# A change to a kernel

A Trainium2 kernel in Tile for eight cores. Each change is traced through the code before it is run; then its result is given, and at the end why.

## The inputs

From the reference program:

~~~python
kernel_name = 'mk_xattn_seq_d1_seqx_r2_51e4e8'
~~~

The reference program's inputs, by name, type and shape, before any split over the cores:

~~~text
x: bfloat16 [4, 2048, 640]
ctx_768: bfloat16 [4, 154, 384]
L0_xattn_Wq: bfloat16 [640, 640]
L0_xattn_Wk: bfloat16 [384, 640]
L0_xattn_Wv: bfloat16 [384, 640]
L0_xattn_Wq_ca: bfloat16 [4, 640]
L0_xattn_Wk_ca: bfloat16 [384, 640]
L0_xattn_Wv_ca: bfloat16 [384, 640]
L0_xattn_Wout: bfloat16 [640, 640]
L0_xattn_b_out: bfloat16 [640]
~~~

## The kernel

This version passes the check below.

~~~python
import ml_dtypes
import numpy as np
from concourse import mybir, bass
from concourse.libnrt import PhysicalAddress, get_dma_mask_from_physical, logical_to_physical_core_id
BATCH = ("core_a", "core_b")
F32 = mybir.dt.float32
BF = mybir.dt.bfloat16
ALU = mybir.AluOpType
AX = mybir.AxisListType
ACTF = mybir.ActivationFunctionType
H, NH, D, SK, CAD, S = 640, 8, 80, 150, 384, 2048
SC = float(1.0 / np.sqrt(80.0))
CQ = 193
PAIRS = [(j, h) for j in range(5) for h in range(NH) if max(128 * j, D * h) < min(128 * j + 128, D * h + D)]
JH = [[h for (jj, h) in PAIRS if jj == j] for j in range(5)]
JOFF = [PAIRS.index((j, JH[j][0])) for j in range(5)]
def input_shard_spec():
    return {"x": (BATCH, None, None), "ctx_768": (BATCH, None, None)}
def _consts():
    p = np.arange(128)
    m = np.zeros((128, 5, 8), np.float32)
    for j in range(5):
        for h in range(8):
            v = 128 * j + p - D * h
            m[:, j, h] = (v >= 0) & (v < D)
    mask2 = np.stack([((p // 4) % 8) == h for h in range(8)], 1).astype(np.float32)
    sel = np.zeros((128, 128), np.float32)
    for t in range(4):
        sel[t] = (p % 4) == t
    cb = np.concatenate([np.eye(128, dtype=np.float32), sel, m.reshape(128, 40), mask2], 1).astype(ml_dtypes.bfloat16)
    idx = np.linspace(0, CAD - 1, S).astype(np.int64)
    e = np.zeros((2, 98, 1024), np.float32)
    for half in range(2):
        for t in range(1024):
            w = t // 512
            c = idx[1024 * half + t] - 191 * half - 95 * w
            e[half, c, t] = 1.0
    return cb, e.astype(ml_dtypes.bfloat16)
def kernel(tc, ins, outs):
    nc = tc.nc
    out = outs[0]
    x, ctx = ins["x"], ins["ctx_768"]
    W = {k: ins["L0_xattn_" + k][:] if k == "b_out" else ins["L0_xattn_" + k][:, :] for k in ("Wq", "Wk", "Wv", "Wq_ca", "Wk_ca", "Wv_ca", "Wout", "b_out")}
    cb, e = _consts()
    grp = np.repeat(np.eye(32, dtype=np.float32), 4, axis=0)
    id_d = nc.inline_tensor(np.concatenate([np.eye(128, dtype=np.float32), grp], 1), name="const_i")
    cb_d = nc.inline_tensor(cb, name="const_b")
    e_d = nc.inline_tensor(e, name="const_e")
    pid = nc.sync.partition_id()
    half = nc.sync.snap(pid % 2)
    big = tc.sbuf_pool(name="big", bufs=1)
    work = tc.sbuf_pool(name="work", bufs=2)
    psA = tc.psum_pool(name="psA", bufs=2)
    psB = tc.psum_pool(name="psB", bufs=3)
    psU = tc.psum_pool(name="psU", bufs=1)
    with big as bp, work as wp, psA as pa, psB as pb, psU as pu:
        T = lambda shape, dt, name: bp.tile(shape, dt, name=name)
        NT = 8
        y = [T([128, H], BF, f"y{i}") for i in range(NT)]
        EN = mybir.EngineType
        early = tc.sbuf_pool(name="early", bufs=1)
        ep = early.__enter__()
        T2 = lambda shape, dt, name: ep.tile(shape, dt, name=name)
        ctx1 = T2([128, CAD], BF, "ctx1")
        ctx2 = T2([26, CAD], BF, "ctx2")
        can = T2([4, CAD], BF, "can")
        wqca = T2([4, H], BF, "wqca")
        cbt = T([128, cb.shape[1]], BF, "cbt")
        et = T([98, 1024], BF, "et")
        xT = T2([128, 5, 1024], BF, "xT")
        wq = T2([128, 5, H], BF, "wq")
        wqT = T2([128, 5, H], BF, "wqT")
        wk = T2([128, 3, 320], BF, "wk")
        wv = T2([128, 3, 320], BF, "wv")
        wkca = T2([128, 3, H], BF, "wkca")
        wvca = T2([128, 3, 320], BF, "wvca")
        wo = T([128, 5, H], BF, "wo")
        xb = T([128, NT, H], BF, "xb")
        bb = T([128, H], BF, "bb")
        wz = T2([128, 512], BF, "wz")
        mine, far = half * 320, 320 - half * 320
        def wload(t, w):
            nc.sync.dma_start(out=t[:], in_=w.rearrange("(k p) f -> p k f", p=128))
        def wcols(t, w, c0, n0=0):
            nc.sync.dma_start(out=t[:, :, n0:n0 + 320], in_=w[:, bass.ds(c0, 320)].rearrange("(k p) f -> p k f", p=128))
        tok0 = [half * 1024, half * 1024 + 512]
        def xtload(g):
            nc.sync.dma_start_transpose(out=xT[:, :, 512 * g:512 * g + 512], in_=x[0, bass.ds(tok0[g], 512), :])
        manual = tc.manual_schedule(engines={EN.PE, EN.Activation, EN.DVE, EN.Pool, EN.SP})
        manual.__enter__()
        idf_t = T([128, 160], F32, "idf")
        idf = idf_t[:, 0:128]
        nc.scalar.dma_start(out=cbt[:], in_=cb_d[:, :])
        nc.scalar.dma_start(out=wqca[:], in_=W["Wq_ca"])
        nc.scalar.dma_start(out=can[:], in_=ctx[0, 150:154, :])
        xtload(0)
        nc.scalar.dma_start(out=ctx1[:], in_=ctx[0, 0:128, :])
        nc.scalar.dma_start(out=ctx2[:], in_=ctx[0, 128:154, :])
        wcols(wq, W["Wq"], mine)
        wcols(wq, W["Wq"], far, 320)
        halfv = nc.vector.snap(nc.vector.partition_id() % 2)
        xtload(1)
        nc.sync.dma_start_transpose(out=wqT[:], in_=W["Wq"])
        wload(wkca, W["Wk_ca"])
        wcols(wk, W["Wk"], mine)
        wcols(wvca, W["Wv_ca"], mine)
        wcols(wv, W["Wv"], mine)
        nc.sync.dma_start(out=et[:], in_=e_d[bass.ds(half, 1), :, :].squeeze(0))
        nc.sync.dma_start(out=idf_t[:], in_=id_d[:, :])
        mask1 = cbt[:, 256:296].rearrange("p (j h) -> p j h", h=8)
        mask2 = cbt[:, 296:304]
        idb = cbt[:, 0:128]
        sel = cbt[0:4, 128:256]
        bank = lambda dt=F32, nm="pb": pb.tile([128, 512 if dt == F32 else 1024], dt, name="pb")
        nc.vector.memset(wz[:], 0.0)
        dummy = wp.tile([128, 1], F32, name="dummy")
        nc.scalar.activation(dummy[:], wz[:, 0:1], ACTF.Exp)
        encT = T2([128, 3, 288], BF, "encT")
        caT = T2([128, 3, 160], BF, "caT")
        xbt = T2([128, 16, 8, 32], BF, "xbt")
        vz = T([128, 10, 160], BF, "vz")
        pp = [T([128, 8, 160], BF, f"pp{i}") for i in range(2)]
        nc.gpsimd.memset(encT[:, :, 144:160], 0.0)
        nc.gpsimd.memset(caT[:], 0.0)
        nc.gpsimd.memset(xbt[:, 0:8], 0.0)
        nc.gpsimd.memset(xbt[:, 0:8, :, 24:25], 1.0)
        nc.gpsimd.memset(vz[:, 0:5], 0.0)
        for t in pp:
            nc.gpsimd.memset(t[:, :, 150:160], 0.0)
        ps = bank()
        for i in range(5):
            nc.tensor.matmul(ps[:], wz[:, 0:128], wz[:], start=True, stop=True)
        ps = bank(BF)
        for j in range(5):
            nc.tensor.transpose(ps[:, 4 * j:4 * j + 4], wqca[:, 128 * j:128 * j + 128], idb[0:4, 0:4])
        wbd = T2([128, 5, 8, 4], BF, "wbd")
        nc.vector.tensor_tensor(
            wbd[:], ps[:, 0:20].rearrange("p (j t) -> p j t", t=4).unsqueeze(2).to_broadcast([128, 5, 8, 4]),
            mask1.unsqueeze(3).to_broadcast([128, 5, 8, 4]), ALU.mult)
        ps = bank()
        nc.tensor.matmul(ps[:, 0:CAD], sel, can[:], start=True, stop=True)
        psca = ps
        cabd = T2([128, 8, CQ], BF, "cabd")
        def cabuild(h0, h1):
            nc.vector.tensor_tensor(
                cabd[:, h0:h1], psca[:, bass.ds(halfv * 191, CQ)].unsqueeze(1).to_broadcast([128, h1 - h0, CQ]),
                mask2[:, h0:h1].unsqueeze(2).to_broadcast([128, h1 - h0, CQ]), ALU.mult)
        cabd2 = cabd[:].rearrange("p h c -> p (h c)")
        mu = T([128, 1], F32, "mu")
        fence = T([128, 2], BF, "fence")
        kp = T([128, 4, 128], BF, "kp")
        kraw = T2([128, 2, 128], F32, "kraw")
        kfar = T2([128, 2, 128], F32, "kfar")
        qT = T([128, 5, 1024], BF, "qT")
        pca = {}
        def enctr():
            ps = bank(BF)
            ps3 = ps[:, 0:480].rearrange("p (k c) -> p k c", c=160)
            for k in range(3):
                nc.tensor.transpose(ps3[:, k, 0:128], ctx1[:, 128 * k:128 * k + 128], idb)
                nc.tensor.transpose(ps3[:, k, 128:154], ctx2[:, 128 * k:128 * k + 128], idb[0:26, 0:26])
            nc.vector.tensor_copy(encT[:, :, 0:150], ps3[:, :, 0:150])
            nc.vector.tensor_copy(caT[:, :, 150:154], ps3[:, :, 150:154])
            nc.vector.tensor_copy(encT[:, :, 160:288], encT[:, :, 0:128])
        def kprime(g):
            ps = bank()
            for k in range(5):
                for q in range(4):
                    nc.tensor.matmul(ps[32 * q:32 * q + 32, 0:128], wbd[:, k].rearrange("p h t -> p (h t)"),
                                     xT[:, k, 512 * g + 128 * q:512 * g + 128 * q + 128],
                                     start=(k == 0), stop=(k == 4), skip_group_check=True)
            if g == 0:
                for k in range(5):
                    for q in range(4):
                        nc.tensor.matmul(ps[32 * q:32 * q + 32, 128:129], wbd[:, k].rearrange("p h t -> p (h t)"),
                                         xT[:, k, 0:1], start=False, stop=(k == 4), skip_group_check=True)
                nc.vector.tensor_scalar(kp[:, g, :], ps[:, 0:128], ps[:, 128:129], SC, op0=ALU.subtract, op1=ALU.mult)
                nc.vector.tensor_copy(mu[:], ps[:, 128:129])
            else:
                nc.vector.tensor_scalar(kp[:, g, :], ps[:, 0:128], mu[:], SC, op0=ALU.subtract, op1=ALU.mult)
            nc.vector.tensor_copy(kraw[:, g, :], ps[:, 0:128])
        def kprime_far():
            nc.vector.tensor_scalar(kp[:, 2:4, :], kfar[:], mu[:], SC, op0=ALU.subtract, op1=ALU.mult)
        def quad(g, hp):
            if hp == 0:
                pca[g] = ep.tile([128, 4, 8 * CQ], BF, name="pca", bufs=3)
            t = pca[g]
            ss = [pa.tile([128, 2, 512], F32, name="s") for _ in range(2)]
            for q in range(4):
                nc.tensor.matmul(ss[q // 2][:, q % 2, 0:2 * CQ], kp[32 * q:32 * q + 32, g, :],
                                 cabd2[32 * q:32 * q + 32, 2 * CQ * hp:2 * CQ * hp + 2 * CQ], start=True, stop=True)
            for a in range(2):
                nc.scalar.activation(t[:, 2 * a:2 * a + 2, 2 * CQ * hp:2 * CQ * hp + 2 * CQ], ss[a][:, :, 0:2 * CQ], ACTF.Exp)
        held = {}
        def qproj(g, m, eng=None, k0=0, k1=5):
            if k0 == 0:
                held[g, m] = bank()
            ps = held[g, m]
            for k in range(k0, k1):
                nc.tensor.matmul(ps[:], wq[:, k, 128 * m:128 * m + 128], xT[:, k, 512 * g:512 * g + 512],
                                 start=(k == 0), stop=(k == 4))
            if k1 < 5:
                return
            if eng is None:
                nc.vector.tensor_copy(qT[:, m, 512 * g:512 * g + 512], ps[:])
            else:
                nc.scalar.copy(qT[:, m, 512 * g:512 * g + 512], ps[:])
        u = pu.tile([128, 512], F32, name="u")
        def xbproj(g):
            for a in range(2):
                ps = bank()
                p4 = ps[:].rearrange("p (t h x) -> p t h x", t=2, h=8)
                for t in range(2):
                    kt = 4 * g + 2 * a + t
                    for j in range(5):
                        n = len(JH[j])
                        nc.tensor.matmul(p4[:, t, JH[j][0]:JH[j][0] + n, 0:24], xT[:, j, 128 * kt:128 * kt + 128],
                                         bbk[:, JOFF[j]:JOFF[j] + n, :],
                                         start=(t == 0 and j == 0), stop=(j == 4), skip_group_check=True)
                nc.vector.tensor_copy(xbt[:, 4 * g + 2 * a:4 * g + 2 * a + 2, :, 0:24], p4[:, :, :, 0:24])
        def capv(g):
            for q in range(4):
                kt = 4 * g + q
                for h in range(8):
                    r = 32 * (h % 4)
                    nc.tensor.matmul(u[r:r + 32, CQ * (h // 4):CQ * (h // 4) + CQ], xbt[:, kt, h, :],
                                     pca[g][:, q, CQ * h:CQ * h + CQ],
                                     start=(kt == 0 and h < 4), stop=(kt == 15), skip_group_check=True)
        qd = tc.dram_tile([H, 512], BF, name="qd")
        qh = T([80, 8, 1024], BF, "qh")
        kh = T([80, 8, SK], BF, "kh")
        kT = T2([128, 3, SK], BF, "kT")
        def qmap():
            nc.sync.dma_start(out=qd[:, :].rearrange("(j p) t -> p j t", p=128), in_=qT[:, :, 0:512])
            nc.sync.dma_start(out=qh[:, :, 0:512], in_=qd[:, :].rearrange("(h d) t -> d h t", d=80))
        def remap(dst, src, j, heads):
            for h in heads:
                lo, hi = max(128 * j, D * h), min(128 * j + 128, D * h + D)
                nc.sync.dma_start(out=dst(h)[lo - D * h:hi - D * h], in_=src(j)[lo - 128 * j:hi - 128 * j])
        def qmap1(j):
            remap(lambda h: qh[:, h, 512:1024], lambda j: qT[:, j, 512:1024], j, JH[j])
        def kproj():
            ps = bank()
            for j in range(3):
                m = 128 if j < 2 else 64
                for k in range(3):
                    nc.tensor.matmul(ps[0:m, SK * j:SK * j + SK], wk[:, k, 128 * j:128 * j + m], encT[:, k, 0:SK],
                                     start=(j == 0 and k == 0), stop=(k == 2), skip_group_check=True)
            nc.vector.tensor_scalar_mul(kT[:, 0:2, :].rearrange("p j c -> p (j c)"), ps[:, 0:2 * SK], SC)
            nc.vector.tensor_scalar_mul(kT[0:64, 2, :], ps[0:64, 2 * SK:3 * SK], SC)
            for j in range(3):
                remap(lambda h: kh[:, h, :], lambda j: kT[:, j, :], j, [h for h in JH[j] if h < 4])
        k2 = T([128, 5, 4], F32, "k2")
        k2d = T([128, 5, 3], F32, "k2d")
        k2b = T([128, 5, 8, 3], BF, "k2b")
        bbk = T([128, 12, 24], BF, "bbk")
        def k2proj():
            ps = bank()
            pk = ps[:, 0:20].rearrange("p (j t) -> p j t", t=4)
            for j in range(5):
                for k in range(3):
                    nc.tensor.matmul(pk[:, j, :], wkca[:, k, 128 * j:128 * j + 128], caT[:, k, 150:154],
                                     start=(j == 0 and k == 0), stop=(k == 2), skip_group_check=True)
            nc.vector.tensor_scalar_mul(k2[:], pk, SC)
            nc.vector.tensor_tensor(k2d[:], k2[:, :, 0:3], k2[:, :, 3:4].to_broadcast([128, 5, 3]), ALU.subtract)
            nc.vector.tensor_tensor(k2b[:], k2d[:].unsqueeze(2).to_broadcast([128, 5, 8, 3]),
                                    mask1.unsqueeze(3).to_broadcast([128, 5, 8, 3]), ALU.mult)
        def bproj():
            ps = bank()
            pbm = ps[:, 0:120].rearrange("p (j x) -> p j x", x=24)
            for jo in range(5):
                for j in range(5):
                    nc.tensor.matmul(pbm[:, jo, :], wqT[:, j, 128 * jo:128 * jo + 128], k2b[:, j].rearrange("p h t -> p (h t)"),
                                     start=(jo == 0 and j == 0), stop=(j == 4), skip_group_check=True)
            for j in range(5):
                n = len(JH[j])
                nc.vector.tensor_tensor(
                    bbk[:, JOFF[j]:JOFF[j] + n, :], pbm[:, j, :].unsqueeze(1).to_broadcast([128, n, 24]),
                    mask1[:, j, JH[j][0]:JH[j][0] + n].unsqueeze(2).to_broadcast([128, n, 24]), ALU.mult)
        VC = [sorted({(128 * c) // 160, (128 * c + 127) // 160}) for c in range(10)]
        def vproj(cs, eng):
            ps = bank()
            off, cps = 0, []
            for c in cs:
                n = 80 * len(VC[c])
                st = (128 * c) % 160
                h0 = VC[c][0]
                for k in range(3):
                    nc.tensor.matmul(ps[:, off:off + n], encT[:, k, st:st + 128], wv[:, k, 80 * h0:80 * h0 + n],
                                     start=(c == cs[0] and k == 0), stop=(k == 2), skip_group_check=True)
                split = 160 - st if st else 128
                for i, h in enumerate(VC[c]):
                    lo, hi = (0, min(split, 128)) if i == 0 else (split, 128)
                    r = lo
                    while r < hi:
                        step = min(hi - r, {0: 128, 32: 32, 64: 64, 96: 32}[r])
                        cps.append((r, step, c, 80 * i, off + 80 * i))
                        r += step
                off += n
            for r, step, c, o, po in cps:
                if eng == "act":
                    nc.scalar.copy(vz[r:r + step, c, o:o + 80], ps[r:r + step, po:po + 80])
                else:
                    nc.vector.tensor_copy(vz[r:r + step, c, o:o + 80], ps[r:r + step, po:po + 80])
        v2 = T([128, 4, 80], BF, "v2")
        def v2proj():
            ps = bank()
            for k in range(3):
                nc.tensor.matmul(ps[:, 0:320], caT[:, k, 26:154], wvca[:, k, :], start=(k == 0), stop=(k == 2))
            nc.vector.tensor_copy(v2[96:128].rearrange("p h d -> p (h d)"), ps[96:128, 0:320])
        def v2place():
            for h in range(4):
                c, r = divmod(160 * h + 150, 128)
                nc.sync.dma_start(out=vz[r:r + 4, c, 0:80], in_=v2[124:128, h, :])
        def warm(n):
            ps = bank()
            for i in range(n):
                nc.tensor.matmul(ps[:], wz[:, 0:128], wz[:], start=True, stop=True)
        p2e = T([128, NT, 8, 4], F32, "p2e")
        s4 = T([98, 2, 8, 4], F32, "s4")
        nc.vector.memset(s4[:], 0.0)
        def expand(w):
            ps = bank()
            for i in range(4):
                nc.tensor.matmul(ps[:, 32 * i:32 * i + 32], et[:, 512 * w + 128 * i:512 * w + 128 * i + 128], p2[:, w, :],
                                 start=(i == 0), stop=True, skip_group_check=True)
            p3 = ps[:, 0:128].rearrange("p (i x) -> p i x", x=32)
            for a in range(2):
                o = halfv * 16 if a == 0 else 16 - halfv * 16
                nc.vector.tensor_copy(p2e[:, 4 * w:4 * w + 4, 4 * a:4 * a + 4, :].rearrange("p i h t -> p i (h t)"), p3[:, :, bass.ds(o, 16)])
        st = {}
        def score(i, a, now=True):
            tk = slice(128 * i, 128 * i + 128)
            if a == 0:
                st[i] = dict(nm=wp.tile([128, 8], F32, name="nm"), l=wp.tile([128, 8], F32, name="l"), rl=wp.tile([128, 8], F32, name="rl"),
                             PT=wp.tile([128, 10, 128], BF, name="PT"), O=wp.tile([128, 8, 80], BF, name="O"), OT=wp.tile([128, 5, 128], BF, name="OT"))
            nm, l = st[i]["nm"], st[i]["l"]
            s = pa.tile([128, 2, 512], F32, name="s")
            for k in range(4):
                nc.tensor.matmul(s[:, k // 2, SK * (k % 2):SK * (k % 2) + SK], qh[:, 4 * a + k, tk], kh[:, 4 * a + k, :],
                                 start=(k % 2 == 0), stop=(k % 2 == 1), skip_group_check=True)
            st[i][a] = s
            if now:
                rowmax(i, a)
        def rowmax(i, a):
            nc.vector.tensor_reduce(st[i]["nm"][:, 4 * a:4 * a + 4], st[i][a][:, :, 0:300].rearrange("p b (h k) -> p b h k", k=SK),
                                    AX.X, ALU.max, negate=True)
        def expo(i, a):
            P, nm, l, s = pp[i % 2], st[i]["nm"], st[i]["l"], st[i][a]
            for k in range(4):
                h = 4 * a + k
                nc.scalar.activation(P[:, h, 0:SK], s[:, k // 2, SK * (k % 2):SK * (k % 2) + SK], ACTF.Exp,
                                     bias=nm[:, h:h + 1], accum_out=l[:, h:h + 1])
        def pca_(i, a):
            P, l = pp[i % 2], st[i]["l"]
            hs = slice(4 * a, 4 * a + 4)
            nc.gpsimd.tensor_tensor(P[:, hs, 150:154], p2e[:, i, hs, :], l[:, hs].unsqueeze(2).to_broadcast([128, 4, 4]), ALU.mult)
        def xbadd(i):
            nc.gpsimd.tensor_tensor(xb[:, i, :], xb[:, i, :], bb[:], ALU.add)
        def ptr(i, a):
            PT = st[i]["PT"]
            Pf = pp[i % 2][:].rearrange("p h k -> p (h k)")
            ps = bank(BF)
            for c in range(5):
                cc_ = 5 * a + c
                nc.tensor.transpose(ps[:, 128 * c:128 * c + 128], Pf[:, 128 * cc_:128 * cc_ + 128], idb)
            if a:
                nc.vector.reciprocal(st[i]["rl"][:], st[i]["l"][:])
                nc.vector.tensor_copy(PT[:, 5:10, :].rearrange("p c t -> p (c t)"), ps[:, 0:640])
            else:
                nc.scalar.copy(PT[:, 0:5, :].rearrange("p c t -> p (c t)"), ps[:, 0:640])
        def pv(i, a):
            PT, O, rl, l = st[i]["PT"], st[i]["O"], st[i]["rl"], st[i]["l"]
            ps = bank()
            for c in range(5 * a, 5 * a + 5):
                n = 80 * len(VC[c])
                o = 80 * (VC[c][0] - 4 * a)
                nc.tensor.matmul(ps[:, o:o + n], PT[:, c, :], vz[:, c, 0:n], start=(c == 5 * a), stop=(c == 5 * a + 4), skip_group_check=True)
            nc.vector.tensor_tensor(O[:, 4 * a:4 * a + 4, :], ps[:, 0:320].rearrange("p (h d) -> p h d", d=80),
                                    rl[:, 4 * a:4 * a + 4].unsqueeze(2).to_broadcast([128, 4, 80]), ALU.mult)
        def otr(i):
            O, OT = st[i]["O"], st[i]["OT"]
            Of = O[:].rearrange("p h d -> p (h d)")
            ps, p2_ = bank(BF), pu.tile([128, 1024], BF, name="u")
            for j in range(5):
                o = p2_[:, 128 * (j - 3):128 * (j - 3) + 128] if j >= 3 else ps[:, 128 * j:128 * j + 128]
                nc.tensor.transpose(o, Of[:, 128 * j:128 * j + 128], idb)
            nc.vector.tensor_copy(OT[:, 0:3, :].rearrange("p c t -> p (c t)"), ps[:, 0:384])
            nc.scalar.copy(OT[:, 3:5, :].rearrange("p c t -> p (c t)"), p2_[:, 0:256])
        def wout(i, a):
            OT = st[i]["OT"]
            ps = pu.tile([128, 512], F32, name="u") if a else bank()
            for j in range(5):
                nc.tensor.matmul(ps[:, 0:320], OT[:, j, :], wo[:, j, 320 * a:320 * a + 320], start=(j == 0), stop=(j == 4))
            nc.vector.tensor_tensor(y[i][:, 320 * a:320 * a + 320], ps[:, 0:320], xb[:, i, 320 * a:320 * a + 320], ALU.add)
        LIMIT = 60.0
        camax = T2([128, 1], F32, "camax")
        kmax = T2([128, 1], F32, "kmax")
        okf = T2([1, 2], F32, "okf")
        oki = T2([1, 1], mybir.dt.int32, "oki")
        def guard():
            nc.vector.tensor_reduce(kmax[:], kp[:].rearrange("p g k -> p (g k)"), AX.X, ALU.max, apply_absolute_value=True)
            nc.vector.tensor_tensor(kmax[:], kmax[:], camax[:], ALU.mult)
        def guard2():
            ps = bank()
            nc.tensor.matmul(ps[0:1, 0:32], kmax[:], idf_t[:, 128:160], start=True, stop=True)
            nc.vector.tensor_reduce(okf[:, 0:1], ps[0:1, 0:32], AX.X, ALU.max)
            nc.vector.tensor_scalar(oki[:], okf[:, 0:1], LIMIT, None, op0=ALU.is_le)
        mx4 = T2([98, 4], F32, "mx4")
        mx1 = T2([98, 1], F32, "mx1")
        nmB = T2([98, 2, 128], BF, "nmB")
        pex = T2([128, CQ], BF, "pex")
        cah = T2([128, CQ], BF, "cah")
        kpg = T2([128, 128], BF, "kpg")
        xbh = T2([128, 4, 32], BF, "xbh")
        def exact(tp):
            tph = tp[0:98, :].rearrange("p (w h x) -> p w h x", w=2, h=8)
            with tc.For_i(0, 8) as h:
                nc.vector.tensor_copy(cah[:], cabd[:, bass.ds(h, 1), :].squeeze(1))
                for w in range(2):
                    for q in range(4):
                        ps = bank()
                        nc.tensor.matmul(ps[0:98, :], cah[32 * q:32 * q + 32, 95 * w:95 * w + 98],
                                         kp[32 * q:32 * q + 32].rearrange("p g k -> p (g k)"), start=True, stop=True)
                        nc.vector.tensor_reduce(mx4[:, q:q + 1], ps[0:98, :], AX.X, ALU.max)
                    nc.vector.tensor_reduce(mx1[:], mx4[:], AX.X, ALU.max, negate=True)
                    nc.vector.tensor_copy(nmB[:, w, :], mx1[:].to_broadcast([98, 128]))
                acc = bank()
                nc.tensor.matmul(acc[0:98, 0:64], wz[:, 0:98], wz[:, 0:64], start=True, stop=False, skip_group_check=True)
                with tc.For_i(0, 4) as g:
                    nc.vector.tensor_copy(kpg[:], kp[:, bass.ds(g, 1), :].squeeze(1))
                    nc.vector.tensor_copy(xbh[:], xbt[:, bass.ds(g * 4, 4), bass.ds(h, 1), :].squeeze(2))
                    for q in range(4):
                        ps = bank()
                        nc.tensor.matmul(ps[:, 0:CQ], kpg[32 * q:32 * q + 32, :], cah[32 * q:32 * q + 32, :],
                                         start=True, stop=False, skip_group_check=True)
                        nc.tensor.matmul(ps[:, 0:98], nmB[:, 0, :], idb[0:98, 0:98], start=False, stop=False, skip_group_check=True)
                        nc.tensor.matmul(ps[:, 98:CQ], nmB[:, 1, :], idb[0:98, 3:98], start=False, stop=True, skip_group_check=True)
                        nc.scalar.activation(pex[:], ps[:, 0:CQ], ACTF.Exp)
                        for w in range(2):
                            nc.tensor.matmul(acc[0:98, 32 * w:32 * w + 32], pex[:, 95 * w:95 * w + 98], xbh[:, q, :],
                                             start=False, stop=False, skip_group_check=True)
                nc.vector.tensor_copy(tph[:, :, bass.ds(h, 1), :].squeeze(2), acc[0:98, 0:64].rearrange("p (w x) -> p w x", w=2))
        cabuild(0, 2)
        warm(2)
        kprime(0)
        warm(1)
        quad(0, 0)
        cabuild(2, 4)
        cabuild(4, 6)
        cabuild(6, 8)
        nc.vector.tensor_reduce(camax[:], psca[:, 0:CAD], AX.X, ALU.max, apply_absolute_value=True)
        enctr()
        qproj(0, 0, None, 0, 3)
        quad(0, 1)
        qproj(0, 0, None, 3, 5)
        qproj(0, 1, None, 0, 3)
        quad(0, 2)
        qproj(0, 1, None, 3, 5)
        qproj(0, 2, None, 0, 3)
        quad(0, 3)
        kprime(1)
        nc.gpsimd.tensor_copy(fence[:, 0:1], xT[:, 4, 1023:1024])
        nc.gpsimd.tensor_copy(fence[:, 1:2], wqT[:, 4, 639:640])
        with tc.collective(replica_groups=[list(range(8))], shared_outs=[kfar[:], xbt[:, 8:16], kh[:, 4:8, :], vz[:, 5:10, :]],
                           sems=4, stream="swap") as cx:
            def swap(dst, src, sem):
                for arm in tc.SwitchCoreId([EN.Pool], n=512):
                    rank = arm.logical % 8
                    tgt = logical_to_physical_core_id(arm.logical - rank + (rank ^ 1), arm.node_id_4, trn_type="TRN2")
                    pa_ = PhysicalAddress.from_phys(tgt)
                    cx.remote_dma(dst, src, remote_sem=sem, pid=pa_.pnc, routing_id=pa_.rid,
                                  dma_engine_mask=get_dma_mask_from_physical(arm.pa.phys, tgt))
            swap(kfar[:], kraw[:], cx.sems[0])
            cx.wait_inc(cx.sems[0], 16, acquire=[kfar[:]])
            qproj(0, 2, None, 3, 5)
            quad(1, 0)
            qproj(0, 3)
            quad(1, 1)
            qproj(0, 4)
            qmap()
            quad(1, 2)
            k2proj()
            kproj()
            quad(1, 3)
            kprime_far()
            bproj()
            vproj((3, 4), "dve")
            quad(2, 0)
            xbproj(0)
            v2proj()
            quad(2, 1)
            xbproj(1)
            swap(kh[:, 4:8, :], kh[:, 0:4, :], cx.sems[2])
            swap(xbt[:, 8:16], xbt[:, 0:8], cx.sems[1])
            vproj((0, 1, 2), "dve")
            v2place()
            quad(2, 2)
            guard()
            capv(0)
            quad(2, 3)
            swap(vz[:, 5:10, :], vz[:, 0:5, :], cx.sems[3])
            cx.wait_inc(cx.sems[1], 16, acquire=[xbt[:, 8:16]])
            cx.wait_inc(cx.sems[2], 16, acquire=[kh[:, 4:8, :]])
            cx.wait_inc(cx.sems[3], 16, acquire=[vz[:, 5:10, :]])
            qproj(1, 0)
            qmap1(0)
            nc.sync.dma_start(out=xb[:], in_=x[0, bass.ds(half * 1024, 1024), :].rearrange("(t p) f -> p t f", p=128))
            nc.sync.dma_start(out=bb[:], in_=W["b_out"].partition_broadcast(128))
            nc.sync.dma_start(out=wo[:, 0:2, :], in_=W["Wout"][bass.ds(mine, 256), :].rearrange("(k p) f -> p k f", p=128))
            nc.sync.dma_start(out=wo[0:64, 2, :], in_=W["Wout"][bass.ds(mine + 256, 64), :])
            nc.sync.dma_start(out=wo[64:128, 2, :], in_=W["Wout"][bass.ds(far, 64), :])
            nc.sync.dma_start(out=wo[:, 3:5, :], in_=W["Wout"][bass.ds(far + 64, 256), :].rearrange("(k p) f -> p k f", p=128))
            quad(3, 0)
            guard2()
            capv(1)
            quad(3, 1)
            qproj(1, 1)
            qmap1(1)
            ok = nc.values_load(oki[:], engines=[EN.PE, EN.Activation, EN.DVE, EN.Pool, EN.SP], skip_runtime_bounds_check_because="0/1 flag, only compared")
            quad(3, 2)
            qproj(1, 2)
            qmap1(2)
            xbadd(0)
            xbadd(1)
            quad(3, 3)
            capv(2)
        score(0, 0)
        capv(3)
        us = T2([128, 2, 2, 98], F32, "us")
        rl2 = T([98, 2, 8], F32, "rl2")
        prod = T2([98, 2, 8, 24], F32, "prod")
        m2 = T([98, 2, 8], F32, "m2")
        e4 = T([98, 2, 8, 4], F32, "e4")
        l2 = T([98, 2, 8], F32, "l2")
        p2 = T([98, 2, 32], BF, "p2")
        tp = pu.tile([128, 512], F32, name="u")
        tv = tp[0:98, :].rearrange("p (w h x) -> p w h x", w=2, h=8)
        def soft1(w):
            nc.vector.reciprocal(rl2[:, w], tv[:, w, :, 24])
            nc.vector.tensor_tensor(prod[:, w], tv[:, w, :, 0:24], rl2[:, w].unsqueeze(2).to_broadcast([98, 8, 24]), ALU.mult)
            nc.vector.tensor_reduce(s4[:, w, :, 0:3], prod[:, w].rearrange("p h (y t) -> p y t h", t=3), AX.X, ALU.add)
            nc.vector.tensor_reduce(m2[:, w], s4[:, w], AX.X, ALU.max)
            nc.vector.tensor_tensor(e4[:, w], s4[:, w], m2[:, w].unsqueeze(2).to_broadcast([98, 8, 4]), ALU.subtract)
        def soft2(w):
            nc.scalar.activation(e4[:, w], e4[:, w], ACTF.Exp)
        def soft3(w):
            nc.vector.tensor_reduce(l2[:, w], e4[:, w], AX.X, ALU.add)
            nc.vector.reciprocal(l2[:, w], l2[:, w])
            nc.vector.tensor_tensor(p2[:, w].rearrange("p (h t) -> p h t", t=4), e4[:, w], l2[:, w].unsqueeze(2).to_broadcast([98, 8, 4]), ALU.mult)
        uw = u[:, 0:2 * CQ].rearrange("p (a c) -> p a c", a=2)
        for w in range(2):
            nc.scalar.copy(us[:, w], uw[:, :, 95 * w:95 * w + 98])
        expo(0, 0)
        score(0, 1)
        for w in range(2):
            for a in range(2):
                nc.tensor.transpose(tp[0:98, 256 * w + 128 * a:256 * w + 128 * a + 128], us[:, w, a, :], idf)
        with tc.If(ok >= 1, preferred_fallthrough_block=False) as safe:
            pass
        with safe.Else():
            exact(tp)
        soft1(0)
        qproj(1, 3, "act")
        qmap1(3)
        soft2(0)
        expo(0, 1)
        soft3(0)
        score(1, 0, False)
        qproj(1, 4, None, 0, 3)
        expand(0)
        qproj(1, 4, None, 3, 5)
        qmap1(4)
        pca_(0, 0)
        pca_(0, 1)
        rowmax(1, 0)
        ptr(0, 0)
        ptr(0, 1)
        expo(1, 0)
        pca_(1, 0)
        score(1, 1)
        soft1(1)
        soft2(1)
        expo(1, 1)
        pca_(1, 1)
        pv(0, 0)
        pv(0, 1)
        soft3(1)
        expand(1)
        early.__exit__(None, None, None)
        late = tc.sbuf_pool(name="late", bufs=1)
        lp = late.__enter__()
        evA = [lp.tile([128, 3, H], BF, name=f"evA{i}") for i in range(NT)]
        evB = [lp.tile([128, 4, H], BF, name=f"evB{i}") for i in range(NT)]
        ov = out.rearrange("b (h t p) f -> p t (b h) f", h=2, p=128)
        with tc.collective(replica_groups=[list(range(8))], shared_outs=[t[:] for t in evA + evB], sems=2 * NT) as cc:
            def send(i, c0, c1, sA, sB):
                for arm in tc.SwitchCoreId([EN.Pool], n=512):
                    rank = arm.logical % 8
                    tgt = logical_to_physical_core_id(arm.logical - rank, arm.node_id_4, trn_type="TRN2")
                    pa_ = PhysicalAddress.from_phys(tgt)
                    if rank == 0:
                        if i == 0:
                            cc.wait_entry_barrier(synchronizes=[t[:] for t in evA + evB])
                        cc.wait_inc(sA, 3 * 16, acquire=[evA[i][:, :, c0:c1]])
                        cc.wait_inc(sB, 4 * 8, acquire=[evB[i][:, :, c0:c1]])
                    else:
                        dst = evA[i][:, rank - 1, c0:c1] if rank < 4 else evB[i][:, rank - 4, c0:c1]
                        cc.remote_dma(dst, y[i][:, c0:c1], remote_sem=sA if rank < 4 else sB, pid=pa_.pnc, routing_id=pa_.rid,
                                      dma_engine_mask=get_dma_mask_from_physical(arm.pa.phys, tgt))
                nc.sync.dma_start(out=ov[:, i, 0, c0:c1], in_=y[i][:, c0:c1], cond=(pid == 0))
                nc.sync.dma_start(out=ov[:, i, 1:4, c0:c1], in_=evA[i][:, :, c0:c1], cond=(pid == 0))
                nc.sync.dma_start(out=ov[:, i, 4:8, c0:c1], in_=evB[i][:, :, c0:c1], cond=(pid == 0))
            for i in range(1, NT + 1):
                n = i + 1 < NT
                if n:
                    score(i + 1, 0)
                if i < NT:
                    ptr(i, 0)
                otr(i - 1)
                if i < NT:
                    ptr(i, 1)
                if n:
                    expo(i + 1, 0)
                    pca_(i + 1, 0)
                    score(i + 1, 1)
                    expo(i + 1, 1)
                    pca_(i + 1, 1)
                    xbadd(i + 1)
                if i < NT:
                    pv(i, 0)
                wout(i - 1, 0)
                if i < NT:
                    pv(i, 1)
                wout(i - 1, 1)
                send(i - 1, 0, 640, cc.sems[2 * i - 2], cc.sems[2 * i - 1])
        manual.__exit__(None, None, None)
        late.__exit__(None, None, None)
~~~

## The check

Each version is built for the chip and then run in the instruction-level simulator with its race detector on. The run must end, and the outputs must be finite and agree with the reference within bounds. A version can fail by a data race, a semaphore race, a deadlock, NaN or inf, wrong values, a read of memory that it has not written, or a refusal by the build. The simulator fills memory that was never written with NaN and refuses most reads of bytes that still belong to an earlier tile. Tile gives a tile its slot at its first write; tiles of one tag take their slots in the order in which the code first writes them, while other ready work may be reordered; a deadlock over slots is found when the kernel is built.

## Change 1, to the kernel above

~~~diff
--- before.py
+++ after.py
@@ -199,8 +199,10 @@
             for k in range(k0, k1):
                 nc.tensor.matmul(ps[:], wq[:, k, 128 * m:128 * m + 128], xT[:, k, 512 * g:512 * g + 512],
                                  start=(k == 0), stop=(k == 4))
-            if k1 < 5:
-                return
+            if k1 == 5 and eng != "later":
+                qevac(g, m, eng)
+        def qevac(g, m, eng=None):
+            ps = held[g, m]
             if eng is None:
                 nc.vector.tensor_copy(qT[:, m, 512 * g:512 * g + 512], ps[:])
             else:
@@ -345,9 +347,9 @@
         def rowmax(i, a):
             nc.vector.tensor_reduce(st[i]["nm"][:, 4 * a:4 * a + 4], st[i][a][:, :, 0:300].rearrange("p b (h k) -> p b h k", k=SK),
                                     AX.X, ALU.max, negate=True)
-        def expo(i, a):
+        def expo(i, a, k0=0, k1=4):
             P, nm, l, s = pp[i % 2], st[i]["nm"], st[i]["l"], st[i][a]
-            for k in range(4):
+            for k in range(k0, k1):
                 h = 4 * a + k
                 nc.scalar.activation(P[:, h, 0:SK], s[:, k // 2, SK * (k % 2):SK * (k % 2) + SK], ACTF.Exp,
                                      bias=nm[:, h:h + 1], accum_out=l[:, h:h + 1])
@@ -536,18 +538,27 @@
         p2 = T([98, 2, 32], BF, "p2")
         tp = pu.tile([128, 512], F32, name="u")
         tv = tp[0:98, :].rearrange("p (w h x) -> p w h x", w=2, h=8)
-        def soft1(w):
-            nc.vector.reciprocal(rl2[:, w], tv[:, w, :, 24])
-            nc.vector.tensor_tensor(prod[:, w], tv[:, w, :, 0:24], rl2[:, w].unsqueeze(2).to_broadcast([98, 8, 24]), ALU.mult)
-            nc.vector.tensor_reduce(s4[:, w, :, 0:3], prod[:, w].rearrange("p h (y t) -> p y t h", t=3), AX.X, ALU.add)
-            nc.vector.tensor_reduce(m2[:, w], s4[:, w], AX.X, ALU.max)
-            nc.vector.tensor_tensor(e4[:, w], s4[:, w], m2[:, w].unsqueeze(2).to_broadcast([98, 8, 4]), ALU.subtract)
-        def soft2(w):
-            nc.scalar.activation(e4[:, w], e4[:, w], ACTF.Exp)
-        def soft3(w):
-            nc.vector.tensor_reduce(l2[:, w], e4[:, w], AX.X, ALU.add)
-            nc.vector.reciprocal(l2[:, w], l2[:, w])
-            nc.vector.tensor_tensor(p2[:, w].rearrange("p (h t) -> p h t", t=4), e4[:, w], l2[:, w].unsqueeze(2).to_broadcast([98, 8, 4]), ALU.mult)
+        def soft1():
+            for w in range(2):
+                nc.vector.reciprocal(rl2[:, w], tv[:, w, :, 24])
+            for w in range(2):
+                nc.vector.tensor_tensor(prod[:, w], tv[:, w, :, 0:24], rl2[:, w].unsqueeze(2).to_broadcast([98, 8, 24]), ALU.mult)
+            for w in range(2):
+                nc.vector.tensor_reduce(s4[:, w, :, 0:3], prod[:, w].rearrange("p h (y t) -> p y t h", t=3), AX.X, ALU.add)
+            for w in range(2):
+                nc.vector.tensor_reduce(m2[:, w], s4[:, w], AX.X, ALU.max)
+            for w in range(2):
+                nc.vector.tensor_tensor(e4[:, w], s4[:, w], m2[:, w].unsqueeze(2).to_broadcast([98, 8, 4]), ALU.subtract)
+        def soft2():
+            for w in range(2):
+                nc.scalar.activation(e4[:, w], e4[:, w], ACTF.Exp)
+        def soft3():
+            for w in range(2):
+                nc.vector.tensor_reduce(l2[:, w], e4[:, w], AX.X, ALU.add)
+            for w in range(2):
+                nc.vector.reciprocal(l2[:, w], l2[:, w])
+            for w in range(2):
+                nc.vector.tensor_tensor(p2[:, w].rearrange("p (h t) -> p h t", t=4), e4[:, w], l2[:, w].unsqueeze(2).to_broadcast([98, 8, 4]), ALU.mult)
         uw = u[:, 0:2 * CQ].rearrange("p (a c) -> p a c", a=2)
         for w in range(2):
             nc.scalar.copy(us[:, w], uw[:, :, 95 * w:95 * w + 98])
@@ -556,21 +567,20 @@
         for w in range(2):
             for a in range(2):
                 nc.tensor.transpose(tp[0:98, 256 * w + 128 * a:256 * w + 128 * a + 128], us[:, w, a, :], idf)
+        qproj(1, 3, "later")
+        score(1, 0, False)
         with tc.If(ok >= 1, preferred_fallthrough_block=False) as safe:
             pass
         with safe.Else():
             exact(tp)
-        soft1(0)
-        qproj(1, 3, "act")
+        soft1()
+        expo(0, 1, 0, 2)
+        soft2()
+        expo(0, 1, 2, 4)
+        soft3()
+        expand(0)
+        qevac(1, 3, "act")
         qmap1(3)
-        soft2(0)
-        expo(0, 1)
-        soft3(0)
-        score(1, 0, False)
-        qproj(1, 4, None, 0, 3)
-        expand(0)
-        qproj(1, 4, None, 3, 5)
-        qmap1(4)
         pca_(0, 0)
         pca_(0, 1)
         rowmax(1, 0)
@@ -579,14 +589,14 @@
         expo(1, 0)
         pca_(1, 0)
         score(1, 1)
-        soft1(1)
-        soft2(1)
+        expand(1)
+        qproj(1, 4, None, 0, 3)
         expo(1, 1)
         pca_(1, 1)
         pv(0, 0)
         pv(0, 1)
-        soft3(1)
-        expand(1)
+        qproj(1, 4, None, 3, 5)
+        qmap1(4)
         early.__exit__(None, None, None)
         late = tc.sbuf_pool(name="late", bufs=1)
         lp = late.__enter__()
~~~

### Trace

1. Hunks in the diff's order.
   - `qproj`/`qevac`: the copy out of `held[g, m]` becomes its own function, and `eng="later"` leaves it to the caller. Touches tag `pb` (3 slots of one bank) and `qT`.
   - `expo(i, a, k0=0, k1=4)`: the head loop can be split. Touches `P`, `l`, `nm` and a slot of tag `s`.
   - `soft1/2/3`: both halves `w` run in one call, step by step. Touches `rl2`, `prod`, `s4`, `m2`, `e4`, `l2`, `p2`, and reads `tp` (tag `u`, 1 slot).
   - Main block: `qproj(1, 3, "later")` and `score(1, 0, False)` move ahead of `tc.If`; `qevac(1, 3, "act")` and `qmap1(3)` come after `expand(0)`.
   - Tail: `expand(1)` moves up; `qproj(1, 4)` brackets `expo(1, 1)` and the two `pv` calls.

2. `qproj` callers. For `(0, 0, None, 0, 3)`, k1 is 3, so there is no copy. For `(…, 3, 5)`, k1 is 5 and `eng` is None, so `qevac` copies on VectorE, as the old code did. Full calls such as `qproj(0, 3)` behave likewise. For `(1, 3, "later")`, k runs 0..4 with `start=(k == 0)` and no copy; `qevac(1, 3, "act")` later takes `ps = held[1, 3]` and copies with `nc.scalar.copy`. ScalarE may read PSUM. Each of the ten (g, m) pairs is evacuated exactly once.

3. Does `held[1, 3]` starve `exact` of banks? It takes one `pb` slot before the If and frees it only after. Earlier `pb` tiles (`guard2`, `xbproj`, `qproj(1, 2)`) all have VectorE readers issued before the If. Inside `exact` two slots remain. In the first part each `ps` is one matmul and one `tensor_reduce`, so two slots rotate over 8 tiles. Then `acc` takes one slot and a single slot serves the `ps` of the inner loop.

4. Inner-loop trip q=0: three matmuls into `ps`, the Exp reads it into `pex`, then the `acc` matmuls read `pex`. At q=1 the first write to the next `ps` follows those `acc` matmuls on TensorE, so the Exp that frees the old bank has already been required. q=3 and the following g trip are the same. After the inner loop `acc` is copied to `tph` and freed before the next h. One slot suffices.

5. Could slots be handed out strictly round-robin, so that a tile in `exact` needs the held one? The old `exact` held `acc` over four g trips of four `ps` each, with 3 slots; a strict rotation would have come back to `acc`'s slot on the third `ps`, with `acc` freed only after the loop. That version builds, and slots come from a free pool. The longer life of `held[1, 3]` therefore costs capacity only, and step 4 shows the capacity is enough.

6. Tag `s`, two slots of two banks. `score(0, 0)` and `score(0, 1)` hold both. `score(1, 0, False)` needs the first: its readers are `rowmax(0, 0)`, inside `score(0, 0)`, and `expo(0, 0)`, both written before the If. So nothing before the If waits for anything after it. Both slots then stay live over the If, and `exact` uses no `s` tile. `score(1, 1)` takes the slot of `score(0, 1)`, whose last reader is `expo(0, 1, 2, 4)`, earlier on ScalarE. No cycle.

7. Operands of the moved reads. `score(1, 0)` reads `qh[:, k, 128:256]`, written by `qmap` for columns 0:512, and `kh[:, 0:4]`, written by `kproj`'s remap. `qproj(1, 3)` reads `wq` columns 384:512 and `xT` columns 512:1024, both loaded at the start. `st[1]` is made by the a == 0 branch before `rowmax(1, 0)`, and its tiles have 2 buffers.

8. `soft1()`: `tv` is read after the transposes or after `exact`. Columns 0:24 and 24 of each 32 were written for w=0 and w=1, since four 128-column transposes fill 512. `s4[..., 3]` holds the early memset zero. `e4[:, w]`, `p2[:, w]` and the rest are disjoint by w. The same-engine chain on VectorE is not made safe by queue order, as the Trainium skill's VectorE page warns; the dependencies are tracked per tile access, so each gets its wait.

9. Order of `expo(0, 1, 0, 2)`, `soft2`, `expo(0, 1, 2, 4)`: heads 4, 5, then 6, 7; bias from `rowmax(0, 1)`, issued inside `score(0, 1)`. All eight columns of `l` exist before `pca_(0, 1)` and the `reciprocal` in `ptr(0, 1)`. Do ScalarE and VectorE wait on each other in a ring? `soft2` needs `soft1`, `soft3` needs `soft2`, `expand(0)` needs `soft3`; each is later in writing, so no edge points backward.

10. `expand(0)` reads `p2[:, 0]`, writes `p2e[:, 0:4]`, and `pca_(0, ·)` and `pca_(1, ·)` read rows 0 and 1 of that. `expand(1)` writes rows 4:8, first read by `pca_(4, ·)` in the loop. No row is read before it is written.

11. Banks after the If: `held[1, 3]`, `expand(0)`, `ptr(0, 0)` fill three; `ptr(0, 1)` needs one freed, and `expand(0)`'s copies and `qevac(1, 3)` come before it. `expand(1)` follows `ptr` copies. Then `held[1, 4]` stays open over `pv(0, 0)` and `pv(0, 1)`, which use two others. Does an interleaved `start` clear its bits? By the Trainium skill's PSUM page a `first_mm` clears only its own 2 KiB bank, and the groups sit in different banks, so the k=3,4 matmuls accumulate properly.

12. `qmap1(3)` and `qmap1(4)` read `qT` after its copies and fill parts of `qh[..., 512:1024]` in heads 4 to 7, first read by `score(4, 1)` at loop trip i=3. `qproj(1, 4, None, 3, 5)` is the last reader of `wq` and `xT`, and precedes `early.__exit__`; the `late` tiles wait on those releases. `qT` is in `big`.

13. No step left a fault. No semaphore of either collective is touched, no new buffer is added, and the arithmetic is unchanged. The riskiest access is `held[1, 3]` alive across `exact`; `acc = bank()` over the inner loop, with one slot left, closes it. The version is expected to pass.

Verdict before the run: it passes the check (chance of passing: 90 in 100).

### Result

The version deadlocked.

~~~text
concourse.bass_interp.DeadlockException: Deadlock detected!
Tile pb_2938 (needed by I-2924, BassTileConditionalBlock from kernel.py::572) is waiting for a slot of tag 'pb' (without tag= or offset=, a tile's tag is its name) of pool 'psB' (bufs=3); only 1 of that tag's slots is held (by pb_2907), but this control-flow block can't start until as many are free as its body uses.
If the tiles on a line above must be live at the same time, raise bufs= for their tag or give some of them another tag.
Core 0, ins I-3011, InstReciprocal from kernel.py::543 deadlocked waiting for instruction I-3010, InstTensorCopy from kernel.py::445 to complete in instruction I-3011
Core 0, ins I-3011, InstReciprocal from kernel.py::543 deadlocked waiting for instruction I-2924, BassTileConditionalBlock from kernel.py::572 to start in instruction I-3011
Core 0, ins I-3012, InstReciprocal from kernel.py::543 deadlocked waiting for instruction I-3010, InstTensorCopy from kernel.py::445 to complete in instruction I-3012
Core 0, ins I-3012, InstReciprocal from kernel.py::543 deadlocked waiting for instruction I-3011, InstReciprocal from kernel.py::543 to start in instruction I-3012
Core 0, ins I-3013, InstTensorTensor from kernel.py::545 deadlocked waiting for instruction I-3010, InstTensorCopy from kernel.py::445 to complete in instruction I-3013
Core 0, ins I-3013, InstTensorTensor from kernel.py::545 deadlocked waiting for instruction I-3011, InstReciprocal from kernel.py::543 to complete in instruction I-3013
Core 0, ins I-3013, InstTensorTensor from kernel.py::545 deadlocked waiting for instruction I-3012, InstReciprocal from kernel.py::543 to start in instruction I-3013
Core 0, ins I-3014, InstTensorTensor from kernel.py::545 deadlocked waiting for instruction I-3010, InstTensorCopy from kernel.py::445 to complete in instruction I-3014
Core 0, ins I-3014, InstTensorTensor from kernels/tile_own_
~~~

## Trying a fix

The message says that the conditional block I-2924 needs tile `pb_2938`, while `pb_2907` holds one of the three slots of tag `pb`; the block starts only when as many are free as its body uses. The printed report is cut off. In the code `exact` opens `ps` and `acc` by `bank()`, all of tag `pb`, and likely counts for all three slots. `qproj(1, 3, "later")` fills `held[1, 3]` before `tc.If`, so `pb_2907` is likely that tile. Its only reader, `qevac(1, 3, "act")`, stands after `soft1()`, which waits for the block: the move of that copy below the If set off the cycle. The repair must free the bank before the If. PSUM has none to add: 4 + 3 + 1 banks are taken. The early matmuls can stay where they are.

~~~diff
--- before.py
+++ after.py
@@ -570,4 +570,5 @@
         qproj(1, 3, "later")
         score(1, 0, False)
+        qevac(1, 3, "act")
         with tc.If(ok >= 1, preferred_fallthrough_block=False) as safe:
             pass
@@ -580,5 +581,4 @@
         soft3()
         expand(0)
-        qevac(1, 3, "act")
         qmap1(3)
         pca_(0, 0)
~~~

With the copy before `tc.If`, all three `pb` slots can be free when the block starts. The copy depends only on matmuls written before it and writes `qT` in `big`. Tag `s` stays full over the block, but `exact` opens no `s` tile. The hidden risk is the tail, where `held[1, 4]` spans both `pv` calls; two slots remain there and their readers come earlier in each queue, so a second fault looks unlikely. Chance of passing: 90 in 100.

The patched version passed the check.

The run confirms that the bank had to be free before `tc.If` and that the early matmuls may stay; the patched version was not run on a chip. The patch cures the fault for the check. It gives up the copy's place behind `expand(0)`. Directly after `qproj(1, 3, "later")` is another place, untested. One phrase is false: "the move of that copy below the If". The copy already stood below; the matmuls moved above.

## Why change 1 failed

The deciding rule comes from the message: the block "can't start until as many are free as its body uses". One of three slots was held and the two free ones did not suffice, so the body of `exact` counts for three. In the kernel before the change, `qproj(1, 3, "act")` stood wholly after the block, with matmuls and copy together, so no `pb` tile was open across it.

On a chip. The build stops while the instructions are being ordered, so no program exists and nothing reaches a chip.

The trace in hindsight. Step 3 raised the right question and closed it wrongly: "Inside `exact` two slots remain." It assumed that the body takes its slots one at a time as it runs. Step 4 ("One slot suffices") and step 5 (the longer life "costs capacity only") built on that, and both conclusions are false here, because the held bank also keeps the block from starting. An `If` block is scheduled as one discrete unit, and nothing inside interleaves with outside work. The printed code showed the rest: thirteen `bank()` calls are traced in `exact` (8, 1, 4) under a tag with three slots.

Step 5's rotation argument concerned a passing version that holds no `pb` tile across the If, so it could not vouch for this one. Step 6's "nothing before the If waits for anything after it" looks the wrong way: the If itself waited for something after it. Step 9's search for backward edges left out the block. Step 13 named the right risk and cited `acc = bank()`, which closes nothing. The patched version keeps the early matmuls and `score(1, 0, False)` above the block, and both slots of tag `s` live over it; that did no harm, since `exact` takes none of them.

To carry over. When a change leaves a tile that the block's body does not use live across a `tc.If`, and the body opens all its tiles of that tag itself, as `exact` does here, count the tiles of that tag traced in the body, at most the tag's slots, and require that many slots free before the block starts. If the held tile's last reader is kept after the block, as here under `manual_schedule`, that slot will never return in time.
